# A change to a kernel

A Trainium2 kernel in raw Bass. Each change is traced through the code before it is run; then its result is given, and at the end why.

## The inputs

From the reference program:

~~~python
kernel_name = 'mk_recurrent_d4_jaxref_r8_984bf0'
~~~

The reference program's inputs, by name, type and shape:

~~~text
L0_attn_x: float32 [1, 2048, 128]
L0_attn_Wq: float32 [128, 128]
L0_attn_bq: float32 [128]
L0_attn_Wk: float32 [128, 128]
L0_attn_bk: float32 [128]
L0_attn_Wv: float32 [128, 128]
L0_attn_bv: float32 [128]
L0_attn_Wo: float32 [128, 128]
L0_attn_bo: float32 [128]
L0_ffn_weight: float32 [128, 128]
L0_ffn_aux_weight1: float32 [128, 128]
L0_ffn_aux_weight2: float32 [128, 128]
L0_ffn_bias: float32 [128]
L1_attn_Wq: float32 [128, 128]
L1_attn_bq: float32 [128]
L1_attn_Wk: float32 [128, 128]
L1_attn_bk: float32 [128]
L1_attn_Wv: float32 [128, 128]
L1_attn_bv: float32 [128]
L1_ffn_router_weight: float32 [32, 128]
L1_ffn_e_score_bias: float32 [32]
L1_ffn_gate_up_proj: float32 [32, 128, 128]
L1_ffn_down_proj: float32 [32, 128, 64]
L1_ffn_shared_gate_w: float32 [128, 128]
L1_ffn_shared_up_w: float32 [128, 128]
L1_ffn_shared_down_w: float32 [128, 128]
L2_attn_W_qkv: float32 [384, 128]
L2_attn_b_qkv: float32 [384]
L2_ffn_Wg: float32 [128, 24]
L2_ffn_W1: float32 [24, 128, 512]
L2_ffn_b1: float32 [24, 512]
L2_ffn_W2: float32 [24, 512, 128]
L2_ffn_b2: float32 [24, 128]
L2_ffn_ln_hid_w: float32 [4, 512]
L2_ffn_ln_hid_b: float32 [4, 512]
L2_ffn_ln_out_w: float32 [128]
L2_ffn_ln_out_b: float32 [128]
L3_attn_qw: float32 [128, 128]
L3_attn_kw: float32 [128, 128]
L3_attn_vw: float32 [128, 128]
L3_attn_ow: float32 [128, 128]
L3_ffn_Wr: float32 [128, 8]
L3_ffn_br: float32 [8]
L3_ffn_W1: float32 [8, 128, 512]
L3_ffn_b1: float32 [8, 512]
L3_ffn_W2: float32 [8, 512, 128]
L3_ffn_b2: float32 [8, 128]
~~~

## The kernel

This version passes the check below. Parts that the changes do not touch are left out, as marked.

~~~python
from contextlib import ExitStack
import concourse.bass as bass
import numpy as np
from concourse import mybir
F32, BF16, I32 = mybir.dt.float32, mybir.dt.bfloat16, mybir.dt.int32
ALU, ACT, AX = mybir.AluOpType, mybir.ActivationFunctionType, mybir.AxisListType
T = 2048
D = 128
P = 128
NT = T // P
BLK = 512
NB = T // BLK
TPB = BLK // P
HEADS = 16
HD = D // HEADS
PARTS = 3
PRODUCTS = (3, 3, 1)
STK = sum(PRODUCTS) * HD
HALF = 64
# ... lines 20 to 30 left out
        self.engine, self.sem, self.n = engine, sem, 0
# ... lines 32 to 35 left out
class Stage:
# ... lines 37 to 40 left out
    def __exit__(self, *said):
        done = self.ctx.__exit__(*said)
        self.nc.clear_and_free_semaphores(self.sems)
        self.nc.all_engine_barrier()
        return done
    def sb(self, name, shape, dt=F32):
        return self.ctx.enter_context(self.nc.sbuf_tensor(f"{self.tag}_{name}", list(shape), dt))
    def ps(self, name, shape, dt=F32):
        return self.ctx.enter_context(self.nc.psum_tensor(f"{self.tag}_{name}", list(shape), dt))
    def sem(self, name):
        sem = self.nc.alloc_semaphore(f"{self.tag}_{name}")
# ... lines 52 to 62 left out
def load_constants(nc, K, A):
    with Stage(nc, "load") as S:
# ... lines 65 to 70 left out
        def _(sp):
            for dst, src in first:
                sp.dma_start(dst, src).then_inc(loaded, 16)
            for dst, n in ((K.squares, "squares"), (K.narrow, "narrow")):
                sp.dma_start(dst[:], A[n]).then_inc(K.weights_loaded, 16)
# ... lines 76 to 78 left out
        def _(dve):
# ... lines 80 to 86 left out
            dve.tensor_copy(K.ident_low[:, :], K.ident[HALF:P, :]).then_inc(made, 1)
            dve.tensor_scalar(K.neg_below_low[:, :], masks[HALF:P, 1, :], NEG, None, ALU.mult).then_inc(made, 1)
class Norm:
    def __init__(self, K, S, layer, pT):
        self.K, self.layer, self.pT = K, layer, pT
        self.mv = S.sb("norm_mv", [P, NT, 2])
        self.var, self.rstd, self.tmp = (S.sb(f"norm_{n}", [P, NT]) for n in ("var", "rstd", "tmp"))
        self.order, self.normed, self.turned, self.kept = (
            S.sem(f"norm_{n}") for n in ("order", "normed", "turned", "kept"))
    def act(self, act):
        for c in range(NB):
            act.wait_ge(self.turned, c + 1)
            act.activation(self.K.xnT[:, c * BLK:(c + 1) * BLK], self.pT[:, c % 2, :], ACT.Copy).then_inc(self.kept, 1)
    def dve(self, dve):
        K, mv = self.K, self.mv
# ... lines 102 to 114 left out
    def pe_turn(self, pe, c):
        if c >= 2:
            pe.wait_ge(self.kept, c - 1)
# ... lines 118 to 121 left out
    def pe(self, pe, block):
        for c in range(NB + 1):
            if c < NB:
                self.pe_turn(pe, c)
            if c >= 1:
                pe.wait_ge(self.kept, c)
# ... lines 128 to 131 left out
        self.K = K
# ... lines 133 to 161 left out
        K, E, SH = self.K, L3_E, [P, NT, L3_E]
# ... lines 163 to 211 left out
        if i == 6:
            chain(dve.tensor_tensor(base, base, chosen, ALU.mult))
            chain(dve.reduce_sum(self.slot[:, :], base, AX.X))
            dve.tensor_copy(K.slot3_i[:, :], self.slot[:, :])
        if i == 7:
            SB = [P, L3_TILES, E]
            chain(dve.tensor_tensor(self.behind[:, :, :], K.iota[:, 0:L3_TILES].unsqueeze(2).broadcast_to(SB),
                                    self.end[:, :].unsqueeze(1).broadcast_to(SB), ALU.is_ge))
            chain(dve.reduce_sum(self.expert[:, :], self.behind[:, :, :], AX.X))
            chain(dve.tensor_scalar(self.expert[:, :], self.expert[:, :], float(E - 1), None, ALU.min))
            dve.tensor_copy(K.tile_expert[:, :], self.expert[:, :])
def head_projections(nc, K, layer, wq, wk, wv=None, bq=None, bk=None, rope=None, first=(), loads=()):
    with Stage(nc, f"proj{layer}") as S:
        scale = float(np.float32(HD) ** np.float32(-0.5))
        full = S.sb("full", [P, 4, BLK])
        rest = S.sb("rest", [P, 4, BLK])
        parts = [[S.sb(f"part{w}{a}", [P, T], BF16) for a in range(PARTS)] for w in range(2)]
        pq = S.ps("pq", [P, 4, BLK])
        pv = S.ps("pv", [P, 2, BLK])
        norm = Norm(K, S, layer, pv)
        swp = S.sb("swp", [P, 2, BLK]) if rope else None
        ps_swap = S.ps("ps_swap", [P, 2, BLK]) if rope else None
        scaled = S.sb("scaled", [P, 2, D]) if rope else None
        bias = None if rope else S.sb("bias", [P, 1])
        (projected, vproj, taken, vkept, scaled_q, order, whole, hi, r1, mid, lo) = (
            S.sem(n) for n in ("projected", "vproj", "taken", "vkept", "scaled_q", "order", "whole", "hi", "r1", "mid",
                               "lo"))
        stored = [S.sem(f"stored_{n}") for n in "qk"]
        routing = Top1Routing(nc, K, S, pv[:, 0, :], pv[:, 1, :]) if rope else None
        ones_in = S.sem("ones_in")
        ROUTE_AT, PLACES_AT = (0, 1, 2, 5, 6, 6, 7, 8), 5
        block = S.block()
        N = 2 * NB
# ... lines 245 to 254 stand in the diff
                sp.dma_start(dst, src).then_inc(sem, 16)
            if rope:
                sp.wait_ge(K.rope_loaded, 32)
            for dst, src, sem in loads:
                sp.dma_start(dst, src).then_inc(sem, 16)
            for w in range(2):
                for a, done in enumerate((hi, mid, lo)):
                    sp.wait_ge(done, NB * (w + 1))
# ... lines 263 to 278 stand in the diff
                w, b = divmod(n, NB)
                cols = slice(b * BLK, (b + 1) * BLK)
                if n == 0:
                    pe.wait_ge(K.weights_loaded, WEIGHT_LOADS)
                    if rope:
                        pe.wait_ge(scaled_q, 2)
                if n >= 4:
                    pe.wait_ge(whole, n - 3)
                mm = pe.matmul(pq[:, n % 4, :], w_qk[w], K.xnT[:, cols], start=True, stop=True)
                if rope:
                    if n >= 2:
                        pe.wait_ge(whole, n - 1)
                    mm = pe.matmul(ps_swap[:, n % 2, :], w_swapped[w], K.xnT[:, cols], start=True, stop=True)
                mm.then_inc(projected, 1)
                if rope and n == PLACES_AT:
                    routing.pe_places(pe)
            early = 2 if rope else NB
            norm.pe(pe, lambda b: project(b) if b < early else None)
            if rope:
                routing.pe_logits(pe)
            for n in range(early, N):
                project(n)
            if rope:
                pe.wait_ge(routing.counted, 1)
            for t in range(NT if rope else 0):
                if t % TPB == 0 and t >= 2 * TPB:
                    pe.wait_ge(vkept, t // TPB - 1)
                mm = pe.matmul(pv[:, t // TPB % 2, t % TPB * P:(t % TPB + 1) * P], K.xnT[:, t * P:(t + 1) * P],
                               wv, start=True, stop=True)
                if t % TPB == TPB - 1:
                    mm.then_inc(vproj, 1)
        def v_block(c):
            return K.v[:, c * TPB:(c + 1) * TPB, :], pv[:, c % 2, :].rearrange("p (t d) -> p t d", d=D)
        @block.scalar
        def _(act):
            if rope:
                act.wait_ge(K.weights_loaded, WEIGHT_LOADS)
                for i, w in enumerate((wq, rope[0])):
                    act.mul(scaled[:, i, :], w, scale).then_inc(scaled_q, 1)
            norm.act(act)
            if not rope:
                act.wait_ge(K.weights_loaded, WEIGHT_LOADS)
                act.mul(bias[:, :], bq, scale).then_inc(scaled_q, 1)
                act.wait_ge(scaled_q, 1)
            for n in range(N + 1):
                w, b = divmod(n, NB)
                cols = slice(b * BLK, (b + 1) * BLK)
                if n < N and not rope:
                    act.wait_ge(projected, n + 1)
                    if n >= 4:
                        act.wait_ge(r1, n - 3)
                    act.activation(full[:, n % 4, :], pq[:, n % 4, :], ACT.Identity, bias=(bias[:, :], bk)[w],
                                   scale=scale if w == 0 else 1.0).then_inc(taken, 1)
                if n < N:
                    act.wait_ge(whole, n + 1)
                    act.activation(parts[w][0][:, cols], full[:, n % 4, :], ACT.Copy).then_inc(hi, 1)
                if n >= 1:
                    w, b = divmod(n - 1, NB)
                    act.wait_ge(r1, n)
                    act.activation(parts[w][1][:, b * BLK:(b + 1) * BLK], rest[:, (n - 1) % 4, :], ACT.Copy)\
                       .then_inc(mid, 1)
                if rope and n == ROUTE_AT[1]:
                    routing.act_exp(act)
            if rope:
                for c in range(NB):
# ... lines 344 to 350 stand in the diff
            norm.dve(dve)
            dve.wait_ge(K.weights_loaded, WEIGHT_LOADS)
            if rope:
                dve.wait_ge(K.rope_loaded, 32)
            def turn(n):
                w, b = divmod(n, NB)
                cols = slice(b * BLK, (b + 1) * BLK)
                dve.wait_ge(projected, n + 1)
                chain(dve.tensor_tensor(swp[:, n % 2, :], ps_swap[:, n % 2, :], rope[3][:, cols], ALU.mult))
                if n >= 4:
                    dve.wait_ge(hi, n - 3)
                chain(dve.tensor_tensor(full[:, n % 4, :], pq[:, n % 4, :], rope[2][:, cols], ALU.mult))
                dve.tensor_tensor(full[:, n % 4, :], full[:, n % 4, :], swp[:, n % 2, :], ALU.add).then_inc(whole, 1)
            if rope:
                turn(0)
            for n in range(N + 1):
                if rope and n + 1 < N:
                    turn(n + 1)
                if n < N:
                    w, b = divmod(n, NB)
                    dve.wait_ge(hi, n + 1)
                    if n >= 4:
                        dve.wait_ge(lo, n - 3)
                    dve.tensor_tensor(rest[:, n % 4, :], full[:, n % 4, :], parts[w][0][:, b * BLK:(b + 1) * BLK],
                                      ALU.subtract).then_inc(r1, 1)
                if n >= 1:
                    w, b = divmod(n - 1, NB)
                    cols = slice(b * BLK, (b + 1) * BLK)
                    dve.wait_ge(mid, n)
                    dve.tensor_tensor(parts[w][2][:, cols], rest[:, (n - 1) % 4, :], parts[w][1][:, cols],
                                      ALU.subtract).then_inc(lo, 1)
                if rope:
                    for i, at in enumerate(ROUTE_AT):
                        if at == n:
                            routing.dve_step(dve, i)
def query_loads(K, h):
    yield 0, 2 * PARTS * HD, K.parts[0][h].rearrange("a d t -> (a d) t").unsqueeze(0).broadcast_to([2, PARTS * HD, T])
    yield 2 * PARTS * HD, STK, K.parts[0][h, 0]
def key_loads(K, h):
    for part, n in enumerate(PRODUCTS):
        at = sum(PRODUCTS[:part]) * HD
        yield at, at + n * HD, K.parts[1][h, part].unsqueeze(0).broadcast_to([n, HD, T])
def first_queries(K, causal):
# ... lines 394 to 404 stand in the diff
    runs = []
    if causal:
        units = [[piece(u, b) for b in range(NB)] for u in range(4)]
        units += [[piece(u + 8, 3, True)] + [piece(u, b) for b in (1, 2, 3)] for u in range(4, 8)]
        units += [[piece(u, 3, True), piece(u, 2, True), piece(u + 1, 2), piece(u + 1, 3)] for u in (8, 10)]
    else:
        units = [[piece(u, b) for b in range(NB)] for u in range(NT)]
    for i in range(NT):
        hi = (i + 1) * P if causal else T
        blocks = [(b, min(BLK, hi - b * BLK)) for b in range(NB) if b * BLK < hi]
        each = 1 if causal else 2
        for k in range(0, len(blocks), each):
            runs.append((i, blocks[k:k + each], causal and k + each >= len(blocks)))
    return units, runs
def attention_heads(nc, K, layer, causal, scatter=None, spread=()):
    units, runs = causal_plan(causal)
    NU, ITEMS = len(units), len(runs)
    chunks = [(u, k) + piece for u, pieces in enumerate(units) for k, piece in enumerate(pieces)]
    NC = len(chunks)
    first_chunk = [NB * u for u in range(NU + 2)]
    ROUND = 3
    SLACK = 2
    LEAD = SLACK + (ITEMS * 2 // 5 if causal else ITEMS // 4)
    EVEN = 550
    FILLED, RING, SUMS = (3, 3, 2) if causal else (4, 3, 1)
    before = [sum(len(blocks) for _, blocks, _ in runs[:j]) for j in range(ITEMS + 1)]
    BLOCKS = before[-1]
    load = [EVEN + sum(c1 - c0 for _, _, c0, c1, _ in pieces) for pieces in units]
    upto = [round(ITEMS * sum(load[:u]) / sum(load)) for u in range(NU + 1)]
    TURN_UNIT = min(u for u in range(NU) if upto[u] + LEAD >= ITEMS + SLACK)
    TURN_AT = first_chunk[TURN_UNIT + 1] + RING
    EVENTS = NC + 1
    def ahead(u):
        return [(1, j) if j < ITEMS else (2, j - ITEMS) for j in range(upto[u] + LEAD, upto[u + 1] + LEAD)]
    with Stage(nc, f"heads{layer}") as S:
        qs = [K.first_q] + [S.sb(f"qs{i}", [P, T], BF16) for i in range(1, ROUND)]
        ks = [K.first_k] + [S.sb(f"ks{i}", [P, T], BF16) for i in range(1, ROUND)]
        vh = [S.sb(f"vh{i}", [P, NT, VW]) for i in range(ROUND)]
        ot = [S.sb(f"ot{i}", [P, SUMS, BLK]) for i in range(ROUND)]
        probs = [S.sb(f"probs{i}", [P, T]) for i in range(2)]
        run_max = S.sb("run_max", [P, NT, NB])
        neg_max = S.sb("neg_max", [P, NT])
        left, warm = S.sb("left", [P, NT]), S.sb("warm", [P, 1])
        if causal:
            mask_end, masked_out = S.sb("mask_end", [P, BLK], BF16), S.sb("masked_out", [P, TPB, BLK], BF16)
        max_parts = S.sb("max_parts", [P, P // NT, NT], BF16)
        max_rows = S.sb("max_rows", [PARTS * NT, P], BF16)
        pS = S.ps("pS", [P, RING, BLK])
        pM = S.ps("pM", [P, FILLED, BLK])
        pO = S.ps("pO", [P, SUMS, BLK])
        preset, scored, exped, filled, taken, splitting, split, rows_in, v_in, used, ot_kept, zeroed = (
            S.sem(n) for n in ("preset", "scored", "exped", "filled", "taken", "splitting", "split", "rows_in", "v_in",
                               "used", "ot_kept", "zeroed"))
        v_preset, masked_set = S.sem("v_preset"), S.sem("masked_set")
        feed = None if causal else FirstFeedForward(K, S, pS, probs)
        divide = None if causal else Denominators(K, S, ot[(HEADS - 1) % ROUND][:, 0, :])
        ones_set = [None] + [S.sem(f"ones_set{i}") for i in range(1, ROUND)]
        stacked = [K.first_loaded[causal]] + [S.sem(f"stacked{i}") for i in range(1, ROUND)]
# ... lines 463 to 469 stand in the diff
            for h in range(HEADS):
                one_head(h // ROUND, h % ROUND)
        def exists(p, c):
            return not isinstance(p, int) or ROUND * p + c < HEADS
        def place(p, c, n):
            return n + (1 if n >= TURN_AT and exists(p, c + 1) else 0)
        def load_stacks(p, c):
            h = ROUND * p + c
            for half in (0, HALF):
                for row, end, src in query_loads(K, h):
                    yield qs[c % ROUND][half + row:half + end, :], src, stacked[c % ROUND]
                for row, end, src in key_loads(K, h):
                    yield ks[c % ROUND][half + row:half + end, :], src, stacked[c % ROUND]
        def split_max(queue, g):
            queue.wait_ge(splitting, 4 * g + 1)
            if g > 0:
                queue.wait_ge(rows_in, 16 * PARTS * g)
            queue.tensor_copy(max_parts[:, 0, :], neg_max[:, :]).then_inc(splitting, 1)
            queue.wait_ge(splitting, 4 * g + 2)
            queue.tensor_tensor(left[:, :], neg_max[:, :], max_parts[:, 0, :], ALU.subtract).then_inc(splitting, 1)
            queue.wait_ge(splitting, 4 * g + 3)
            queue.tensor_copy(max_parts[:, 1, :], left[:, :]).then_inc(splitting, 1)
            queue.wait_ge(splitting, 4 * g + 4)
            queue.tensor_tensor(max_parts[:, 2, :], left[:, :], max_parts[:, 1, :], ALU.subtract).then_inc(split, 1)
        def store_sums(queue, h, c, stored):
            for b in range(NB):
                queue.dma_start(K.head_out[h, :, b * BLK:(b + 1) * BLK], ot[c][b * 32:b * 32 + HD + 1, 0, :])\
                     .then_inc(stored, 16)
            for k, b in SECOND:
                queue.dma_start(K.head_more[h, :, (b - 2) * BLK:(b - 1) * BLK], ot[c][k * 32:k * 32 + HD + 1, 1, :])\
                     .then_inc(stored, 16)
        LAST = HEADS - 1
        def store_last(queue, turn):
            queue.wait_ge(ot_kept, LAST + 2)
            kept = ot[LAST % ROUND]
            pieces = [(K.head_out[LAST, :, b * BLK:(b + 1) * BLK], kept[b * 32:b * 32 + HD + 1, 0, :]) for b in range(NB)]
            pieces += [(K.head_more[LAST, :, (b - 2) * BLK:(b - 1) * BLK], kept[k * 32:k * 32 + HD + 1, 1, :])
                       for k, b in SECOND]
            for dst, src in pieces[turn::2]:
                queue.dma_start(dst, src).then_inc(last_stored, 16)
        @block.sync
        def _(sp):
# ... lines 512 to 515 left out
            def one_head(p, c):
                if exists(p, c + 2):
                    for i, (dst, src, sem) in enumerate(load_stacks(p, c + 2)):
                        sp.wait_ge(scored, EVENTS * (ROUND * p + c) + 2 + 2 * i)
                        sp.dma_start(dst, src).then_inc(sem, 16)
# ... lines 521 to 525 left out
                for dst, src, sem in spread[ROUND * p + c:ROUND * p + c + 1]:
                    sp.dma_start(dst, src).then_inc(sem, 16)
            sp.wait_ge(ones_set[1], 1)
            for dst, src, sem in load_stacks(0, 1):
                sp.dma_start(dst, src).then_inc(sem, 16)
# ... lines 531 to 536 left out
            if causal:
# ... lines 538 to 544 left out
        def _(pool):
            def take_v(p, c):
# ... lines 547 to 549 left out
                pool.tensor_copy(vh[c % ROUND][:, :, 0:HD], K.v[:, :, bass.ds(h * HD, HD)]).then_inc(v_in, 1)
            def one_head(p, c):
# ... lines 552 to 559 left out
                if not causal and exists(p, c + 1):
                    split_max(pool, h + 1)
                if feed and h == 1:
                    feed.pool_gate_bias(pool)
                if scatters:
                    pool.wait_ge(used, NU * h + 8)
                    scatter.tile(pool, 2 * h + 1)
                if exists(p, c + 1):
                    pool.wait_ge(ot_kept, h + 2)
                    store_sums(pool, h, c, ot_stored[c])
                if scatter and h == NT // 2:
                    scatter.finish(pool)
            for i in range(1, ROUND):
                pool.memset(ks[i][HALF // 2:HALF, :], 1.0).then_inc(ones_set[i], 1)
                pool.wait_ge(ones_set[i], 1)
            for i in range(ROUND):
                pool.memset(vh[i][:, :, HD:VW], 0.0).then_inc(zeroed, 1)
            pool.wait_ge(zeroed, ROUND)
            for i in range(ROUND):
                pool.memset(vh[i][:, :, HD:HD + 1], 1.0).then_inc(v_preset, 1)
            pool.wait_ge(v_preset, ROUND)
            if feed:
                pool.wait_ge(feed.ffn_kept, feed.STEPS)
            take_v(0, 0)
            if not causal:
                split_max(pool, 0)
            every_head(one_head)
        @block.tensor
        def _(pe):
            def bank_of(c, j, k):
                return (BLOCKS * c + before[j] + k) % FILLED
            def fill(p, c, j):
                n = BLOCKS * (ROUND * p + c) + before[j + 1]
                i, blocks, _ = runs[j]
# ... lines 594 to 599 stand in the diff
                    rows = slice(HALF, HALF + STK)
                    mm = pe.matmul(pM[:, bank_of(c, j, k), 0:w], qs[c % ROUND][rows, i * P:(i + 1) * P],
                                   ks[c % ROUND][rows, b * BLK:b * BLK + w], start=True, stop=True)
                mm.then_inc(filled, 1)
            def turn(p, c, event):
                e, slot = event
                if not isinstance(e, int) or e >= RING:
                    pe.wait_ge(exped, e - RING + 1)
                pe.wait_ge(split, ROUND * p + c + 1)
                pe.transpose(pS[:, slot, :].bitcast(BF16)[:, 0:P], max_parts[:, :, :].rearrange("p a t -> p (a t)"),
                             K.ident_b[:, :]).then_inc(scored, 1)
            def score_chunk(p, c, n):
                h = ROUND * p + c
                _, _, u, _, c0, c1, _ = chunks[n]
                e = EVENTS * h + place(p, c, n) + 1
                slot = (EVENTS * c + place(p, c, n) + 1) % RING
                if n == 0:
                    pe.wait_ge(rows_in, 16 * PARTS * (h + 1))
                if not isinstance(e, int) or e >= RING:
                    pe.wait_ge(exped, e - RING + 1)
                diag = causal and c0 == u * P
                rows, mask = slice(0, STK + PARTS), slice(0, HALF)
                mm = pe.matmul(pS[:, slot, 0:c1 - c0], ks[c % ROUND][rows, u * P:(u + 1) * P],
                               qs[c % ROUND][rows, c0:c1], start=True, stop=not diag)
                if diag:
                    pe.matmul(pS[:, slot, 0:P], K.ident_b[mask, :], K.neg_below[mask, :], start=False, stop=False)
                    mm = pe.matmul(pS[:, slot, 0:P], K.ident_low[:, :], K.neg_below_low[:, :], start=False,
                                   stop=True)
                mm.then_inc(scored, 1)
            def sum_unit(p, c, u):
                h = ROUND * p + c
                if u == 0:
                    pe.wait_ge(v_in, h + 1)
                    pe.wait_ge(ot_kept, h + 1)
                pe.wait_ge(exped, EVENTS * h + place(p, c, first_chunk[u + 1] - 1) + 2)
                for k, (t, b, c0, c1, second) in enumerate(units[u]):
                    group = [n for n, ch in enumerate(chunks) if (ch[1], ch[6]) == (k, second)]
# ... lines 637 to 641 left out
            def one_head(p, c):
                for u in range(NU):
# ... lines 644 to 647 left out
                    if causal:
# ... lines 649 to 651 left out
                    for k in range(len(new) + 1):
                        for (d, j), at in zip(todo, behind):
                            if at == k:
# ... lines 655 to 679 left out
        def _(act):
# ... lines 681 to 688 left out
            def one_head(p, c):
                h = ROUND * p + c
                for n, (u, k, _, b, c0, c1, _) in enumerate(chunks):
                    if not causal and n == RING and h > 0:
# ... lines 693 to 706 left out
            if not causal:
# ... lines 708 to 712 left out
        def _(dve):
            def take(p, c, j):
# ... lines 715 to 717 left out
                at = [(BLOCKS * c + before[j] + k) % FILLED for k in range(len(blocks))]
                if not causal:
                    both = pM[:, at[0]:at[0] + 2, :]
                    dve.reduce_max(run_max[:, i, blocks[0][0] // 2:blocks[0][0] // 2 + 1], both.rearrange("p k c -> p (k c)"),
                                   AX.X).then_inc(taken, 2)
                else:
                    for (b, w), bank in zip(blocks, at):
# ... lines 725 to 737 left out
                if causal:
# ... lines 739 to 741 left out
            def one_head(p, c):
# ... lines 743 to 745 left out
                for u in range(NU):
                    if causal and u == NU - 1:
# ... lines 748 to 753 left out
            if causal:
# ... lines 755 to 772 left out
        self.K, self.ring, self.probs = K, ring, probs
# ... lines 774 to 776 left out
        K, ring = self.K, self.ring.shape[1]
# ... lines 778 to 796 left out
        K, ring = self.K, self.ring.shape[1]
# ... lines 798 to 816 left out
        K = self.K
# ... lines 818 to 824 left out
class Denominators:
    def __init__(self, K, S, last):
        self.K, self.last = K, last
# ... lines 828 to 832 left out
    def sp_others(self, sp):
        K, n, rows = self.K, self.others, slice(0, self.others * HD)
        sp.dma_start(self.packed[rows, :], K.head_out[0:n, HD, :].rearrange("h (c t) -> h c t", c=HD))\
          .then_inc(self.den_in, 16)
        sp.dma_start(K.sums0[rows, :], K.head_out[0:n, 0:HD, :]).then_inc(self.rows_in, 16)
        sp.wait_ge(self.inverted, 1)
        sp.dma_start(K.head_inv[0:n].rearrange("h (c t) -> (h c) t", c=HD), self.packed[rows, :])\
          .then_inc(self.inv_stored, 16)
        sp.wait_ge(self.inv_stored, 16)
        sp.dma_start(K.inv0[rows, :], K.head_inv[0:n].unsqueeze(1).broadcast_to([n, HD, T])).then_inc(self.rows_in, 16)
    def sp_last(self, sp):
        K, rows = self.K, slice(self.others * HD, P)
        for b in range(NB):
            sp.dma_start(K.sums0[rows, b * BLK:(b + 1) * BLK], self.last[b * 32:b * 32 + HD, :])\
# ... lines 847 to 849 left out
    def spread_inverse(self, queue, turn):
        K, rows = self.K, slice(self.others * HD, P)
        queue.wait_ge(self.last_inverted, 1)
        for b in range(turn, NB, 2):
            row = b * 32 + HD
            queue.dma_start(K.inv0[rows, b * BLK:(b + 1) * BLK],
                            self.inv_last[row:row + 1, :].unsqueeze(1).broadcast_to([1, HD, BLK]))\
                 .then_inc(K.last_in[b], 16)
    def dve_others(self, dve):
        rows = slice(0, self.others * HD)
# ... lines 860 to 899 left out
        self.K, self.A = K, A
# ... lines 901 to 934 left out
        K, E = self.K, L1_E
# ... lines 936 to 976 left out
def attention_row_sums(nc, K, A, layer, wq, wk, wv, bq, bk, bv, loads=()):
    scale = float(np.float32(1.0) / np.sqrt(np.float32(D)))
    with Stage(nc, f"rowsum{layer}") as S:
# ... lines 980 to 985 left out
        (projected, kept, vproj, vkept, scored, maxed, exped, order) = (
            S.sem(n) for n in ("projected", "kept", "vproj", "vkept", "scored", "maxed", "exped", "order"))
# ... lines 988 to 991 left out
        def _(sp):
            for dst, src, sem in loads:
                sp.dma_start(dst, src).then_inc(sem, 16)
            routing.store(sp)
        @block.tensor
        def _(pe):
# ... lines 998 to 1004 left out
            pe.wait_ge(kept, NB)
# ... lines 1006 to 1010 left out
            pe.wait_ge(kept, 2 * NB)
            pe.wait_ge(vkept, NB)
            routing.pe_logits(pe, LOGITS)
            for i in range(NT):
# ... lines 1015 to 1018 left out
                hi = (i + 1) * P
                for b in range(-(-hi // BLK)):
                    c0, c1 = b * BLK, min((b + 1) * BLK, hi)
                    diag = c1 == hi
# ... lines 1023 to 1031 left out
        def _(act):
            norm.act(act)
            for n in range(2 * NB):
                w, b = divmod(n, NB)
                act.wait_ge(projected, n + 1)
                act.activation((qT, kT)[w][:, b * BLK:(b + 1) * BLK], pS[w][:, b * BLK:(b + 1) * BLK], ACT.Identity,
                               bias=(bq, bk)[w][:, :]).then_inc(kept, 1)
            for i in range(NT):
                if i == 1:
                    routing.act_exp(act)
                hi = (i + 1) * P
# ... lines 1043 to 1045 left out
                act.activation(probs[:, i % 2, 0:hi], pS[i % 2][:, 0:hi], ACT.Exp, bias=neg[:, i:i + 1], scale=scale,
# ... lines 1047 to 1215 left out
class Attention2:
    def __init__(self, K, S, banks):
        self.K = K
# ... lines 1219 to 1228 left out
        (self.projected, self.kept, self.vproj, self.vkept, self.scored, self.maxed, self.exped, self.turned,
         self.turn_kept, self.summed, self.inverted, self.finished, self.order) = (
            S.sem(n) for n in ("projected", "kept", "vproj", "vkept", "scored", "maxed", "exped", "turned",
                               "turn_kept", "summed", "inverted", "finished", "att_order"))
        self.groups = [i // TPB + 1 for i in ATT_ORDER]
        self.before = [sum(self.groups[:s]) for s in range(NT + 1)]
    def pe_project(self, pe, w, b):
        if w == 1:
            pe.wait_ge(self.kept, b + 1)
# ... lines 1238 to 1248 left out
    def act_project(self, act):
        for n in range(2 * NB):
            w, b = divmod(n, NB)
            act.wait_ge(self.projected, n + 1)
            act.activation((self.qT, self.kT)[w][:, b * BLK:(b + 1) * BLK], self.pS[:, b, :], ACT.Identity,
                           bias=self.b_qk[w]).then_inc(self.kept, 1)
# ... lines 1255 to 1260 left out
    def pe_step(self, pe, s):
        K = self.K
# ... lines 1263 to 1281 left out
        if s == 0:
            pe.wait_ge(self.kept, 2 * NB)
# ... lines 1284 to 1341 left out
def layer2(nc, K, A):
# ... lines 1343 to 1345 left out
    with Stage(nc, "second") as S:
# ... lines 1347 to 1351 left out
        def part(n):
            return work[:, n * NT * E:(n + 1) * NT * E].rearrange("p (t e) -> p t e", e=E)
        raw, shifted, gates, hit, cand, prod, base = (part(n) for n in range(7))
        chosen, kept = [part(7), part(8)], [part(9), part(10)]
# ... lines 1356 to 1400 left out
        def few_at(j):
            at = j % 2 * L2_AT_ONCE
            return few[:, at:at + L2_AT_ONCE, :]
        X_AT = [0, 1, 2, 3, 4, 5, 6, 7, 4, 5, 6, 7]
        def x_rows_at(j):
            at, rows = X_AT[j], slice(X_AT[j] % 4 * L2_AT_ONCE, (X_AT[j] % 4 + 1) * L2_AT_ONCE)
            if at < 4:
                return K.g[0:R, rows, :]
            return few_at(at) if at < 6 else K.s[0:R, (at - 6) * L2_AT_ONCE:(at - 5) * L2_AT_ONCE, :]
        @block.sync
        def _(sp):
# ... lines 1412 to 1417 left out
            for k, n in enumerate(("L2_ffn_ln_out_w", "L2_ffn_ln_out_b")):
                sp.dma_start(ln_out[:, k, :], A[n].unsqueeze(0).partition_broadcast(P)).then_inc(ln_out_in, 16)
            def load_norm(c):
                for k, n in enumerate(("L2_ffn_ln_hid_w", "L2_ffn_ln_hid_b")):
# ... lines 1422 to 1471 left out
        def _(pe):
# ... lines 1473 to 1482 left out
            for c in range(2):
                pe.wait_ge(picked, c + 1)
                for t in range(NT):
# ... lines 1486 to 1491 left out
                    for n, (o, j) in enumerate(adds):
# ... lines 1493 to 1497 left out
            def turn_x(j):
# ... lines 1499 to 1501 left out
                for at in range(L2_AT_ONCE):
                    mm = pe.transpose(pX[:, at, :], x_rows_at(j)[:, at, :], K.ident[0:R, 0:R])
                mm.then_inc(x_turned, 1)
            def open_tile(n):
                e = n % E
                j, at = divmod(n, L2_AT_ONCE)
                if at == 0:
# ... lines 1509 to 1516 left out
                pe.matmul(pY[0:R, n % 2, :], xT[:, j % 2, at, :], w[:, e, :], start=True, stop=False)
# ... lines 1518 to 1520 left out
            for n in range(L2_TILES):
                open_tile(n)
                j, at = divmod(n, L2_AT_ONCE)
                if at == 1 and j + 1 < 2 * L2_LOADS:
                    turn_x(j + 1)
                if n - E in ATT_BEHIND:
                    pe.wait_ge(xT_kept, min(j + (2 if at >= 1 else 1), 2 * L2_LOADS))
# ... lines 1528 to 1554 left out
            for half in (range(E), range(E, L2_TILES)):
                turn_hid(half[0])
                for n in half:
                    if n + 1 in half:
# ... lines 1559 to 1563 left out
        def _(act):
# ... lines 1565 to 1576 left out
            for n in range(L2_TILES):
# ... lines 1578 to 1581 left out
                j, at = divmod(n, L2_AT_ONCE)
                if at == 1 and j + 1 < 2 * L2_LOADS:
# ... lines 1584 to 1596 left out
            def keep_y(n):
                j, at = divmod(n, L2_AT_ONCE)
# ... lines 1599 to 1601 left out
                if at == 0 and j >= 2:
                    act.wait_ge(y_stored[j % 2], 16 * (j // 2))
                act.activation(few_at(j)[:, at, :], pY[0:R, n % 2, 0:D], ACT.Copy).then_inc(y_kept, 1)
# ... lines 1605 to 1608 left out
            for half in (range(E), range(E, L2_TILES)):
                keep_hT(half[0])
                for n in half:
                    if n + 1 in half:
# ... lines 1613 to 1623 left out
        def _(dve):
# ... lines 1625 to 1644 left out
            for c in range(2):
                dve.wait_ge(located, c + 1)
                chain(dve.scalar_tensor_tensor(kept[c], loc[c], float(L2_CAP), chosen[c], ALU.is_lt, ALU.mult))
                chain(dve.tensor_tensor(prod, gates, kept[c], ALU.mult))
                chain(dve.reduce_sum(weight[:, c, :], prod, AX.X))
                chain(dve.tensor_tensor(prod, loc[c], base, ALU.add))
                chain(dve.tensor_tensor(prod, prod, kept[c], ALU.mult))
                chain(dve.reduce_sum(slot[:, c, :], prod, AX.X))
                chain(dve.reduce_sum(held[:, c, :], kept[c], AX.X))
# ... lines 1654 to 1767 left out
        def _(pool):
# ... lines 1769 to 1776 left out
            def gather(c):
                for t in range(TPB * c, TPB * (c + 1)):
                    if t >= TPB:
                        pool.wait_ge(taken, t - TPB + 1)
                    for k, dst in enumerate((got0[t], got1[t])):
                        pool.indirect_dma_start(
                            out=dst, out_offset=None, in_=K.h_slots[c // 2],
# ... lines 1784 to 1830 left out
class Top1Scatter:
    def __init__(self, nc, K):
        self.K, self.scattered = K, nc.alloc_semaphore("scattered3")
        self.listed = nc.alloc_semaphore("listed3")
    def tile(self, pool, t):
        K = self.K
# ... lines 1837 to 1853 left out
        K = self.K
# ... lines 1855 to 1858 left out
def experts_top1(nc, K, out):
    RING, rows, rows_in = L3_RING, K.rows3, K.rows3_in
    with Stage(nc, "experts3") as S:
# ... lines 1862 to 1868 left out
        turned, turn_kept, w1_kept, opened_a, opened_b, rectified_a, rectified_b, closed, kept = (
            S.sem(n) for n in ("turned", "turn_kept", "w1_kept", "opened_a", "opened_b", "rectified_a", "rectified_b",
                               "closed", "kept"))
# ... lines 1872 to 1881 left out
        LAST = L3_TILES - 1
# ... lines 1883 to 1898 left out
        def _(pool):
            for half in range(2):
                pool.dma_start(packed[half * P // 2:(half + 1) * P // 2, :],
                               K.head_out[:, HD, half * T // 2:(half + 1) * T // 2].rearrange("h (c t) -> h c t", c=HD // 2))\
                    .then_inc(den_in, 16)
            pool.dma_start(packed_more[P // 2:P, :], K.head_more[:, HD, :].rearrange("h (c t) -> h c t", c=HD // 2))\
                .then_inc(den_in, 16)
            pool.dma_start(sums[:, :], K.head_out[:, 0:HD, :]).then_inc(sums_in, 16)
            pool.dma_start(sums_more[:, :], K.head_more[:, 0:HD, :]).then_inc(sums_in, 16)
            pool.wait_ge(inverted, 1)
            for half in range(2):
                pool.dma_start(K.head_inv[:, half * T // 2:(half + 1) * T // 2].rearrange("h (c t) -> h c t", c=HD // 2),
                               packed[half * P // 2:(half + 1) * P // 2, :]).then_inc(inv_stored, 16)
            pool.wait_ge(inv_stored, 32)
            pool.dma_start(den[:, :], K.head_inv.unsqueeze(1).broadcast_to([HEADS, HD, T])).then_inc(inv_in, 16)
            for k in range(L3_TILES):
                pool.wait_ge(kept, k + 1)
# ... lines 1916 to 1921 left out
        def _(pe):
# ... lines 1923 to 1927 left out
            def open_tile(k):
# ... lines 1929 to 1931 left out
                for f in range(L3_F):
                    bank, done, free = (pA, opened_a, rectified_a) if f < 2 else (pB, opened_b, rectified_b)
# ... lines 1934 to 1937 left out
                    if f % 2 == 1:
                        mm.then_inc(done, 1)
            def close_tile(k):
                e, n = expert(pe, k), k % 2
                if k >= 2:
                    pe.wait_ge(kept, k - 1)
# ... lines 1944 to 2004 left out
        def _(dve):
# ... lines 2006 to 2024 left out
            def keep_result(k):
                e = expert(dve, k)
                dve.wait_ge(closed, k + 1)
                dve.tensor_tensor(outs[:, k, :], pY[:, k % 2, 0:D], K.b2_3[:, bass.ds(e, 1), :], ALU.add)\
                   .then_inc(kept, 1)
# ... lines 2030 to 2064 left out
def recurrent_layers(nc, A, out):
    with ExitStack() as ctx:
        def sb(name, shape, dt=F32):
            return ctx.enter_context(nc.sbuf_tensor(f"k_{name}", list(shape), dt))
        def dram(name, shape, dt=F32):
            return nc.dram_tensor(f"k_{name}_dram", tuple(shape), dt, kind="Internal").ap()
        K = Kept()
        K.x, K.xn, K.s, K.g, K.v = (sb(n, [P, NT, D]) for n in ("x", "xn", "s", "g", "v"))
        K.xnT = sb("xnT", [D, T])
        K.ident = sb("ident", [P, P])
        K.ident_b, K.above_b, K.ones_b, K.neg_above, K.neg_below = (
            sb(n, [P, P], BF16) for n in ("ident_b", "above_b", "ones_b", "neg_above", "neg_below"))
        K.ident_low, K.neg_below_low = (sb(n, [HALF, P], BF16) for n in ("ident_low", "neg_below_low"))
        K.squares = sb("squares", [D, len(SQUARES), D])
        K.w = {n: K.squares[:, i, :] for i, n in enumerate(SQUARES)}
        K.narrow = sb("narrow", [P, sum(NARROW.values())])
        K.col, at = {}, 0
        for n, width in NARROW.items():
            K.col[n] = K.narrow[:, at:at + width]
            at += width
        K.iota, K.floor, K.after = K.col["c_iota"], K.col["c_floor"], K.col["c_after"]
        K.wr1, K.wg2, K.wr3 = K.col["wr1"], K.col["wg2"], K.col["wr3"]
        K.sgate1, K.sup1, K.sdown1 = K.w["sgate1"], K.w["sup1"], K.w["sdown1"]
        K.rows_of = sb("rows_of", [P, sum(ROWS.values())])
        K.row, at = {}, 0
        for n, width in ROWS.items():
            K.row[n] = K.rows_of[:, at:at + width]
            at += width
        K.stats = sb("stats", [P, NT, 6])
        K.coef = sb("coef", [P, 2, NT])
        K.slot_i, K.place_i = sb("slot_i", [P, 2, NT], I32), sb("place_i", [P, 2, NT], I32)
        K.parts = [dram(f"parts{w}", (HEADS, PARTS, HD, T), BF16) for w in range(2)]
        K.head_out = dram("head_out", (HEADS, HD + 1, T))
        slots_x, slots_hid = ([dram(f"{n}{k}", ((L2_SLOTS + T) * w,)) for k in range(2)]
                              for n, w in (("x_slots", D), ("hid_slots", L2_H)))
        K.x_slots, K.hid_slots = ([a.rearrange("(n d) -> n d", d=w) for a in slots]
                                  for slots, w in ((slots_x, D), (slots_hid, L2_H)))
        K.h_slots, K.y_slots = ([dram(f"{n}{k}", (L2_SLOTS, w)) for k in range(2)]
                                for n, w in (("h_slots", L2_H), ("y_slots", D)))
        slots_x3 = dram("x3_slots", (L3_TILES * P * D,))
        K.x3_slots, K.y_tokens = slots_x3.rearrange("(n d) -> n d", d=D), dram("y_tokens", (T + L3_TILES * P, D))
        K.token_of, K.token_ids = dram("token_of", (L3_TILES * P, 1), I32), sb("token_ids", [P, NT], I32)
        K.rows3_in = [nc.alloc_semaphore(f"rows3_in{n}") for n in range(L3_GROUPS)]
        K.slot_token = sb("slot_token", [P, L3_TILES], I32)
        K.head_more = dram("head_more", (HEADS, HD + 1, T // 2))
        K.head_inv = dram("head_inv", (HEADS, T))
        K.last_in = [nc.alloc_semaphore(f"last_in{b}") for b in range(NB)]
        K.sums0, K.inv0 = K.xnT, K.s[:, :, :].rearrange("p t d -> p (t d)")
        K.to_clear = [a[0:n * w].rearrange("(p c) -> p c", p=P) for a, n, w in (
            *((a, L2_SLOTS, D) for a in slots_x), *((a, L2_SLOTS, L2_H) for a in slots_hid),
            (slots_x3, L3_TILES * P, D))]
        K.slot3_i, K.gate = sb("slot3_i", [P, NT], I32), sb("gate", [P, NT])
        K.tile_expert = sb("tile_expert", [P, L3_TILES], I32)
        K.weights_loaded, K.l1_loaded, K.rope_loaded, K.l3_loaded, K.cleared = (
            nc.alloc_semaphore(n) for n in ("weights_loaded", "l1_loaded", "rope_loaded", "l3_loaded", "cleared"))
        K.clears = 16 * (2 + sum(-(-a.shape[1] // CLEAR) for a in K.to_clear))
        with ExitStack() as layer1:
            def sb1(name, shape, dt=F32):
                return layer1.enter_context(nc.sbuf_tensor(f"k_{name}", list(shape), dt))
            K.zeros = sb1("zeros", [P, CLEAR])
            K.comb1, K.comb_stored = dram("comb1", (L1_E, T)), nc.alloc_semaphore("comb_stored")
            K.row_den, K.row_zero, K.row_inv, K.row_weight = (
                sb1(n, [P, NT]) for n in ("row_den", "row_zero", "row_inv", "row_weight"))
# ... lines 2128 to 2134 stand in the diff
            clears = [(a[:, c:min(c + CLEAR, a.shape[1])], K.zeros[:, 0:min(CLEAR, a.shape[1] - c)], K.cleared)
                      for a in K.to_clear for c in range(0, a.shape[1], CLEAR)]
            clears += [(K.token_of, A["c_spare3"], K.cleared), (K.token_ids[:, :], A["c_ids"], K.cleared)]
            attention_heads(nc, K, 0, causal=False, spread=clears)
            first0.close()
            finish_layer0(nc, K)
            loads = [(dst[:], A[n], K.l1_loaded) for dst, n in ((K.gate1, "gate1"), (K.up1, "up1"), (K.down1, "down1"))]
            attention_row_sums(nc, K, A, 1, K.w["L1_attn_Wq"], K.w["L1_attn_Wk"], K.w["L1_attn_Wv"], K.col["L1_attn_bq"],
                               K.col["L1_attn_bk"], K.row["L1_attn_bv"], loads)
            ffn_top6(nc, K)
        layer2(nc, K, A)
        K.w1_3, K.w2_3 = sb("w1_3", [D, L3_E, L3_H + L3_F]), sb("w2_3", [P, L3_E, L3_F, D])
        K.b2_3, K.rows3 = sb("b2_3", [P, L3_E, D]), sb("rows3", [P, L3_TILES, D])
        with ExitStack() as first3:
            K.first_q, K.first_k = (first3.enter_context(nc.sbuf_tensor(f"heads3_{n}_first", [P, T], BF16)) for n in "qk")
            with ExitStack() as rotary:
                K.cos, K.sin = (rotary.enter_context(nc.sbuf_tensor(f"k_{n}", [D, T], F32)) for n in ("cos", "sin"))
                head_projections(nc, K, 3, K.w["L3_attn_qw"], K.w["L3_attn_kw"], K.w["L3_attn_vw"],
                                 rope=(K.w["L3_qw_swapped"], K.w["L3_kw_swapped"], K.cos, K.sin),
                                 first=[(K.cos[:], A["c_cos"], K.rope_loaded), (K.sin[:], A["c_sin"], K.rope_loaded)],
                                 loads=[(dst[:], src, K.l3_loaded) for dst, src in (
                                     (K.w1_3, A["w1_3"]), (K.w2_3, A["w2_3"]),
                                     (K.b2_3, A["L3_ffn_b2"].partition_broadcast(P)))])
            attention_heads(nc, K, 3, causal=True, scatter=Top1Scatter(nc, K))
        experts_top1(nc, K, out)
def constants():
    i, tok = np.arange(P), np.arange(NT)[None, :] * P + np.arange(P)[:, None]
    masks = np.stack([i[None, :] > i[:, None], i[None, :] < i[:, None], np.ones((P, P), bool)], axis=1)
    c = {"c_ident": np.eye(P), "c_masks": masks, "c_iota": np.broadcast_to(np.arange(L1_E), (P, L1_E)),
         "c_floor": np.where(tok == T - 1, LOWEST, 0.0), "c_after": T - 1 - tok}
    group = np.arange(NT) // (NT // L2_GROUPS)
    c["c_base2"] = np.broadcast_to(L2_HALF * np.arange(L2_E) + L2_PITCH * (group % 2)[:, None], (P, NT, L2_E))
    c["c_spare2"] = L2_SLOTS + T // 2 * np.arange(2)[None, :, None] + (tok % (T // 2))[:, None, :]
    f32 = np.float32
    freq = np.arange(T, dtype=f32)[None, :] * (f32(1) / f32(10000) ** (np.arange(0, HD, 2, dtype=f32) / f32(HD)))[:, None]
    sign = np.where(np.arange(HD) % 2 == 0, -1, 1)[:, None]
# ... lines 2171 to 2175 left out
def layouts(I):
# ... lines 2177 to 2185 left out
    for n, m in enumerate("qkv"):
# ... lines 2187 to 2219 left out
~~~

## The check

Each version is built for the chip and then run in the instruction-level simulator with its race detector on. The run must end, and the outputs must be finite and agree with the reference within bounds. A version can fail by a data race, a semaphore race, a deadlock, NaN or inf, wrong values, a read of memory that it has not written, or a refusal by the build. The simulator fills memory that was never written with NaN and refuses most reads of bytes that still belong to an earlier tile.

## Change 1, to the kernel above

~~~diff
--- before.py
+++ after.py
@@ -245,10 +245,13 @@
         whole = whole if rope else taken
         w_qk = (scaled[:, 0, :] if rope else wq, wk)
         w_swapped = (scaled[:, 1, :], rope[1]) if rope else None
-        def load_first_queries(queue):
+        def load_first_queries(queue, landed):
             queue.wait_ge(stored[0], 16 * PARTS)
             for dst, src in first_queries(K, bool(rope)):
-                queue.dma_start(dst, src).then_inc(K.first_loaded[bool(rope)], 16)
+                queue.dma_start(dst, src).then_inc(landed[bool(rope)], 16)
+        def load_first_keys(queue, landed, part, half):
+            for dst, src in first_keys(K, parts[1][part], part, half):
+                queue.dma_start(dst, src).then_inc(landed[bool(rope)], 16)
         @block.sync
         def _(sp):
             for dst, src, sem in first:
@@ -263,16 +266,19 @@
                     if w == 1:
                         if a == 0:
                             sp.wait_ge(ones_in, 1)
-                        for dst, src in first_keys(K, parts[1][a], a):
-                            sp.dma_start(dst, src).then_inc(K.first_loaded[bool(rope)], 16)
-                    sp.dma_start(K.parts[w][:, a, :, :], parts[w][a][:, :]).then_inc(stored[w], 16)
-                    if rope and (w, a) == (1, 0):
-                        load_first_queries(sp)
+                        load_first_keys(sp, K.first_loaded, a, 0)
+                    if w == 0 or rope:
+                        sp.dma_start(K.parts[w][:, a, :, :], parts[w][a][:, :]).then_inc(stored[w], 16)
             for w in range(2):
                 sp.wait_ge(stored[w], 16 * PARTS)
         @block.gpsimd
         def _(pool):
             pool.memset(K.first_k[HALF // 2:HALF, :], 1.0).then_inc(ones_in, 1)
+            for a, done in enumerate((hi, mid, lo)):
+                pool.wait_ge(done, 2 * NB)
+                load_first_keys(pool, K.first_by_pool, a, HALF)
+                if rope and a == 0:
+                    load_first_queries(pool, K.first_by_pool)
         @block.tensor
         def _(pe):
             def project(n):
@@ -344,7 +350,10 @@
                     act.wait_ge(vproj, c + 1)
                     act.activation(*v_block(c), ACT.Copy).then_inc(vkept, 1)
             else:
-                load_first_queries(act)
+                for a, done in enumerate((hi, mid, lo)):
+                    act.wait_ge(done, 2 * NB)
+                    act.dma_start(K.parts[1][:, a, :, :], parts[1][a][:, :]).then_inc(stored[1], 16)
+                load_first_queries(act, K.first_loaded)
         @block.vector
         def _(dve):
             chain = Chain(dve, order)
@@ -394,11 +403,10 @@
     for half in (0, HALF):
         for row, end, src in query_loads(K, 0):
             yield K.first_q[half + row:half + end, :], src
-def first_keys(K, kept, part):
+def first_keys(K, kept, part, half):
     n, at = PRODUCTS[part], sum(PRODUCTS[:part]) * HD
-    for half in (0, HALF):
-        for k in range(n):
-            yield K.first_k[half + at + k * HD:half + at + (k + 1) * HD, :], kept[0:HD, :]
+    for k in range(n):
+        yield K.first_k[half + at + k * HD:half + at + (k + 1) * HD, :], kept[0:HD, :]
 def causal_plan(causal):
     def piece(u, b, second=False):
         return u, b, max(b * BLK, u * P if causal else 0), (b + 1) * BLK, second
@@ -463,7 +471,8 @@
         ot_stored = [S.sem(f"ot_stored{i}") for i in range(ROUND)]
         last_stored = S.sem("last_stored")
         block = S.block()
-        LOADS, FIRST_LOADS = 10, 4 + 2 * sum(PRODUCTS)
+        LOADS, FIRST_KEYS, FIRST_QUERIES = 10, sum(PRODUCTS), 4
+        FIRST_LOADS = FIRST_KEYS + (0 if causal else FIRST_QUERIES)
         SECOND = sorted({(k, b) for _, k, _, b, _, _, second in chunks if second})
         STORES = NB + len(SECOND)
         def every_head(one_head):
@@ -594,6 +603,8 @@
                 if j == 0:
                     loads = LOADS * (p + c // ROUND + 1) + (FIRST_LOADS - LOADS if c % ROUND == 0 else 0)
                     pe.wait_ge(stacked[c % ROUND], 16 * loads)
+                    if (p, c) == (0, 0):
+                        pe.wait_ge(K.first_by_pool[causal], 16 * (FIRST_KEYS + (FIRST_QUERIES if causal else 0)))
                 if not isinstance(n, int) or n > FILLED:
                     pe.wait_ge(taken, n - FILLED)
                 for k, (b, w) in enumerate(blocks):
@@ -2128,7 +2139,8 @@
             K.gate1, K.up1, K.down1 = sb1("gate1", [D, L1_E * L1_I]), sb1("up1", [D, L1_E * L1_I]), sb1(
                 "down1", [P, L1_J, D])
             first0 = layer1.enter_context(ExitStack())
-            K.first_loaded = [nc.alloc_semaphore(f"first_loaded{i}") for i in range(2)]
+            K.first_loaded, K.first_by_pool = ([nc.alloc_semaphore(f"{n}{i}") for i in range(2)]
+                                               for n in ("first_loaded", "first_by_pool"))
             K.first_q, K.first_k = (first0.enter_context(nc.sbuf_tensor(f"heads0_{n}_first", [P, T], BF16)) for n in "qk")
             load_constants(nc, K, A)
             head_projections(nc, K, 0, K.w["L0_attn_Wq"], K.w["L0_attn_Wk"], bq=K.col["L0_attn_bq"], bk=K.col["L0_attn_bk"])
~~~

### Trace

**Step 1. The hunks.**
1. `load_first_queries` takes a semaphore list; new `load_first_keys` loads one part into one half of `K.first_k`.
2. SP loads half 0 only. SP stores `K.parts[1]` only under `rope`. The Pool queue loads half 64, and under `rope` the queries too.
3. ACT in layer 0 stores `K.parts[1]`, then loads the queries.
4. `first_keys` takes `half`.
5. `FIRST_LOADS` is split.
6. `fill` adds a wait on `first_by_pool` for (0, 0).
7. Two `first_by_pool` semaphores are allocated beside `first_loaded`.

**Step 2. Do the counts add up?** `PRODUCTS` is (3, 3, 1), so one half takes 7 key DMAs. `first_queries` yields two per half, 4 in all. In layer 0, `bool(rope)` is False, index 0: SP adds 7 and ACT 4 to `first_loaded[0]`, and Pool adds 7 to `first_by_pool[0]`. The reader has `FIRST_LOADS` = 7 + 4 = 11 and the second wait at 16·7. In layer 3, index 1: SP adds 7, Pool 7 + 4 = 11, against `FIRST_LOADS` = 7 and a wait of 16·11. All four totals agree.

The later trip through slot 0, head 3 as (1, 0): loads = 10·2 + (11 − 10) = 21, which is 11 + 10; causal gives 20 − 3 = 17, which is 7 + 10. Written as (0, 3), `c // ROUND` is 1 and the value is the same. The last, head 15 as (5, 0), gives 60 + 1 = 61 = 11 + 5·10. Each wait asks for everything issued so far, so increments from two queues cannot meet it early.

**Step 3. Do the keys exist when they are copied?** Pool waits `pool.wait_ge(done, 2 * NB)`, that is 8, on `hi`, `mid`, `lo` in turn. ACT increments `hi` and `mid` once per block, n = 0 to 7, and DVE increments `lo` 8 times. Blocks 4 to 7 are w = 1, so at 8 all of `parts[1][a]` is written. SP asks `NB * (w + 1)` = 8 for w = 1. The names and values match the writers.

**Step 4. Do the writers of `first_k` collide?** The memset covers rows 32 to 63. Half 0 covers rows 0 to 55 and overlaps it; SP still holds `sp.wait_ge(ones_in, 1)` before part 0. Half 64 covers 64 to 119, clear of the memset, so Pool needs no wait on its own `ones_in`. Within a half, part 0 takes rows 0–23, part 1 24–47, part 2 48–55: disjoint.

The queries in `first_q` take rows 0–47 and 48–55 in each half, all from one queue, also disjoint.

**Step 5. Are the queries read after they are stored?** Both callers wait `stored[0]` at 48. SP stores the three w = 0 parts unconditionally (`w == 0 or rope`), so 48 is the full count of three DMAs, which the Trainium skill's page on DMA requires before landed data may be assumed. SP does not wait for Pool, except on `ones_in`, which Pool gives first. No cycle arises there.

**Step 6. Can ACT's new tail block?** The tail follows ACT's loop, which ends at n = 8 with the last `mid`. ACT then waits `hi` 8 and `mid` 8, its own increments, and `lo` 8 from DVE. DVE's last `lo` needs `mid` 8, already issued. SP's closing `sp.wait_ge(stored[w], 16 * PARTS)` needs 48 on `stored[1]`, which the three ACT DMAs give. In layer 3 SP issues those itself. The waits finish.

The stored DRAM parts are later read by `load_stacks` on SP, in the next stage, after that closing wait and the barrier in `__exit__`. The same wait precedes the clearing of `stored`, so no increment comes after the clear. `first_loaded` and `first_by_pool` are not stage semaphores and survive it.

**Step 7. Is every reader of `first_q` and `first_k` behind both waits?** `fill` reads rows 64 to 119, and `score_chunk` reads rows 0 to 58. Both are on PE. The first `fill` of head 0, j = 0, waits both counts; scoring head 0 needs its maximum, made from those fills, through `rows_in`. The write for head 3 into slot 0 waits `scored` of head 1, so it lies behind PE's waits. That `fill(0, 0, 0)` is called with those integers is in left-out lines, but the passing `stacked` wait has the same place.

**Step 8. Does `parts[1]` live long enough?** The key DMAs read stage memory, and nothing in `head_projections` waits for their completion: SP's last waits name `stored` only. Formerly each part's keys preceded its store on SP's queue; now Pool's keys, and SP's in layer 0, have no later store on their queue. The DMA page grants no general completion order across engines, so the old queue order was not a full guarantee either.

In the next stage, early tensors are `qs1`, `qs2`, `ks1`, `ks2` (16 KiB). If addresses are reused in order, they lie over `full` and `rest` (16 KiB); the `vh` and `ot` that follow lie over `parts[0]` at least in part, with `probs` near `parts[1]`. The attention's writes of `probs` come from exponentials of scores, behind PE's waits. `FirstFeedForward(K, S, pS, probs)` also receives `probs` in layer 0, and Pool waits `feed.ffn_kept` before taking V. Whether that writes `probs` before `fill(0, 0, 0)` stands in left-out lines. This is the one suspicion that stays open.

In layer 3 there is no `feed`. `ot` there is 4 KiB each and may reach `parts[1]`, but it is filled from sums behind exponentials. The small tensors' and masks' presets are left out.

**Step 9. Are the new operands legal?** Pool issues bf16 to bf16 copies, no transpose and no cast; SWDGE allows that. ACT's DMA is an ordinary HWDGE store of [128, 2048]. The query source with a step of 0 repeats a source, which the DMA page permits. No space is added in SBUF, and two semaphores are added.

**Step 10. Weighing.** Counts, indices, row ranges and waits close. The riskiest access is the unawaited read of `parts[1][a]` across the stage's end. The printed line that closes the destination side of Pool's copies is `pe.wait_ge(K.first_by_pool[causal], ...)`; the same line covers attention's reuse of the source, with the early feed-forward unseen. A data race there is the leading alternative. The forecast is a pass, held with moderate confidence.

Verdict before the run: it passes the check (chance of passing: 66 in 100).

### Result

The version failed with a data race.

~~~text
RaceCondition: Single-core race (core 0)
WRITE(heads0_probs0) without proper synchronization with prior op READ(proj0_part10) that updates first_loaded0 to 48, but this WRITE only waited on first_loaded0 >= 0. The prior op is SDMA packets on HWDGE queue of SP (qSPDynamicHW) engines 0,1,2,3,4,5,6,7 (#11 on engine 0).
Prior Instruction I-109 :  SP DMACopy out=[dt.bfloat16@heads0_k_first_set+32768:[[2048, 8], [1, 2048]]] in=[dt.bfloat16@proj0_part10_set:[[2048, 8], [1, 2048]]] queue=qSPDynamicHW mode=Copy oob_is_err=True cce_op=AluOpType.bypass single_packet=False ant_dge_precooked=False  update:S[first_loaded0]+=16
Current Instruction I-6150 : ACT Activation wait:S[heads0_ffn]>=1 out=[dt.float32@heads0_probs0_set:[[2048, 128], [1, 512]]] in=[dt.float32@heads0_pS_set:[[1536, 128], [1, 512]], 0, 1, 0] func=ActivationFunctionType.Copy  update:S[heads0_ffn_kept]++1
~~~

## Trying a fix

Step 8 left this suspicion open. I-109 is SP's key copy out of `parts[1][0]` (`proj0_part10`), reaching 48 on `first_loaded0`; I-6150 is the early feed-forward writing `probs[0]` after waiting only `heads0_ffn`.

~~~diff
--- before.py
+++ after.py
@@ -272,4 +272,5 @@
             for w in range(2):
                 sp.wait_ge(stored[w], 16 * PARTS)
+            sp.wait_ge(K.first_loaded[bool(rope)], 16 * (sum(PRODUCTS) + (0 if rope else 4)))
         @block.gpsimd
         def _(pool):
@@ -280,4 +281,5 @@
                 if rope and a == 0:
                     load_first_queries(pool, K.first_by_pool)
+            pool.wait_ge(K.first_by_pool[bool(rope)], 16 * (sum(PRODUCTS) + (4 if rope else 0)))
         @block.tensor
         def _(pe):
~~~

SP and Pool now hold the stage's end until every key copy has landed. The totals are 11 and 7 DMAs in layer 0, 7 and 11 in layer 3, all issued inside the stage, so no wait is partial. ACT's four queries need only `stored[0]`, and Pool's need the same, so no cycle arises. No space or semaphore is added. The remaining risk is another race that this one hid in left-out lines. Chance of passing: 87 in 100.

The patched version passed the check.

The run confirms that both waits together pass the check; neither was tested alone, and the patched version was not run on a chip. The patch cures the fault. The totals also count the query copies, which read no stage memory, so in layer 0 their overlap with the stage's end is given up; layer 3's SP wait is redundant. "ACT's four queries need only `stored[0]`" is false: ACT first waits `hi`, `mid` and `lo`. "Pool's need the same" is false too: Pool first waits `hi` at 8. None of these waits depends on the two added ones, so there is still no cycle.

## Why change 1 failed

Within one ring, a later packet's write comes after an earlier packet's read. In the passing kernel SP stored each part behind its key copies; by the Trainium skill's page on DMA that store runs on all 16 engines, so `stored[1]` at its full count covered the key reads. In layer 0 the change gave the store to ACT, on other rings, so nothing ordered SP's key reads before the feed-forward's write of `probs[0]`. The key copies moved to Pool lost the same cover in both layers. A chip could load corrupted keys; whether timing would show it was not run.

The trace in hindsight. Step 8 found the right spot for SP's key copies in layer 0: "nothing in `head_projections` waits for their completion". It then went wrong with "the old queue order was not a full guarantee either". The store behind the keys was on the same rings, and its completion could not come before their reads; the change removed that for every key copy in layer 0 and for Pool's in layer 3.

Step 10 rests on "the same line covers attention's reuse of the source", with the feed-forward set aside as unseen, and that exception is where it failed: `pe.wait_ge(K.first_by_pool[causal], ...)` holds PE and what follows the fills, not the feed-forward's first write of `probs[0]`. That line also counts only Pool's copies, while the reported read is SP's. The claim "Counts, indices, row ranges and waits close" is false for the waits.

The printed `FirstFeedForward(K, S, pS, probs)` and `pool.wait_ge(feed.ffn_kept, feed.STEPS)` ahead of `take_v(0, 0)` place that work early, and no printed line ties it to the key loads. An unordered read of freed memory should have decided the forecast. Step 10 did name a data race as the leading alternative. The counts in steps 2 and 3 hold.

To carry over. When a DMA moves to another queue, check which earlier DMAs' reads its completion wait was covering through their shared rings, and which later DMA's completion was covering its own reads. Each DMA that reads stage memory needs its reads ordered before that memory is written again: for example by a wait for its own full count, or for the full count of a later DMA that writes on every ring the reading one uses.
